# A change to a kernel

A Trainium2 kernel in Tile for eight cores. Each change is traced through the code before it is run; then its result is given, and at the end why.

## The inputs

From the reference program:

~~~python
kernel_name = 'mk_adaln_d1_jaxref_r4_4d9074'
~~~

The reference program's inputs, by name, type and shape, before any split over the cores:

~~~text
L0_attn_x: bfloat16 [4, 1024, 256]
L0_attn_Wq: bfloat16 [256, 256]
L0_attn_Wv: bfloat16 [256, 256]
L0_attn_Wo: bfloat16 [256, 256]
L0_attn_Wg: bfloat16 [256, 256]
L0_attn_beta: bfloat16 [16]
L0_attn_ln_gamma: bfloat16 [256]
L0_attn_ln_beta: bfloat16 [256]
L0_ffn_Wg: bfloat16 [256, 8]
L0_ffn_bg: bfloat16 [8]
L0_ffn_W1: bfloat16 [8, 256, 1024]
L0_ffn_b1: bfloat16 [8, 1024]
L0_ffn_W2: bfloat16 [8, 1024, 256]
L0_ffn_b2: bfloat16 [8, 256]
L0_c: bfloat16 [4, 256]
L0_wmod: bfloat16 [256, 1536]
~~~

## The kernel

This version passes the check below. Parts that the changes do not touch are left out, as marked.

~~~python
import numpy as np
import concourse.bass as bass
from concourse import mybir
from concourse.kernels.custom_comms.operand import get_peer_info
from concourse.libnrt import PhysicalAddress, logical_to_physical_core_id
BF = mybir.dt.bfloat16
F32 = mybir.dt.float32
I32 = mybir.dt.int32
U32 = mybir.dt.uint32
I16 = mybir.dt.int16
ALU = mybir.AluOpType
ACT = mybir.ActivationFunctionType
AX = mybir.AxisListType
D = 256
NT = 4
E = 8
FF = 1024
N0 = 160
NR = N0 - 128
BS = 64
NOV = 3
NBX = 12
W = E * N0
BIG = 512.0
CAP = 1229.0
GROUPS = [list(range(8))]
PIECES = ((0,), (1,), (2,), (3,))
def _rank_pa(arm, r):
    phys = logical_to_physical_core_id(arm.logical - arm.logical % 8 + r, arm.node_id_4)
    return PhysicalAddress.from_phys(phys, node_id=arm.node_id_4)
def input_shard_spec():
    return {
        "L0_attn_x": (("core_a", "core_b"), None, None),
        "L0_c": (("core_a", "core_b"), None),
    }
def _consts():
# ... lines 37 to 46 left out
    for c in range(8):
# ... lines 48 to 50 left out
        for r in range(8):
            core[c, r, 32:160] = 1.0 if r < c else 0.0
    small = np.zeros((128, 32), np.float32)
    small[:, 0:8] = np.arange(8)
# ... lines 55 to 59 left out
def kernel(tc, ins, outs):
    nc = tc.nc
    V, S, G, T = nc.vector, nc.scalar, nc.gpsimd, nc.tensor
# ... lines 63 to 67 left out
    half = nc.sync.snap(pid % 2)
    from contextlib import ExitStack
    with ExitStack() as st:
        cp = st.enter_context(tc.tile_pool(name="const", bufs=1))
        wp = st.enter_context(tc.tile_pool(name="work", bufs=3))
        sta = ExitStack()
        ap = sta.enter_context(tc.tile_pool(name="att", bufs=1))
        ps = sta.enter_context(tc.tile_pool(name="ps", bufs=5, space=bass.MemoryType.PSUM))
        pwarm = sta.enter_context(tc.tile_pool(name="pwarm", bufs=1, space=bass.MemoryType.PSUM))
        psm = sta.enter_context(tc.tile_pool(name="psm", bufs=1, space=bass.MemoryType.PSUM))
        cnt_i = [0]
        cur = [cp]
        def sb(shape, dt=F32, name=None, pool=None):
            pool = pool or cur[0]
            cnt_i[0] += 1
            return pool.tile(shape, dt, name=(name or "t") + str(cnt_i[0]))
        def pst(shape, dt=F32):
            cnt_i[0] += 1
            return ps.tile(shape, dt, tag="g", name="g" + str(cnt_i[0]))
# ... lines 87 to 93 left out
        wz_ps = pwarm.tile([128, 512], F32, name="wz_ps")
        def fill(n):
            for _ in range(n):
                T.matmul(wz_ps[:], lhsT=wz[:, 0:128], rhs=wz[:], start=True, stop=True)
        x_prev = sb([128, NT, D], BF, "xp")
        nc.scalar.dma_start(out=x_prev[:], in_=x_in[0, 0:512, :].rearrange("(i p) d -> p i d", p=128))
# ... lines 100 to 146 left out
        w1 = sb([128, E, 2, FF], BF, "w1")
        w2 = sb([128, E, 8, D], BF, "w2")
        def wload(e):
            nc.sync.dma_start(out=w1[:, e], in_=ins["L0_ffn_W1"][e].rearrange("(k p) f -> p k f", p=128))
            nc.sync.dma_start(out=w2[:, e], in_=ins["L0_ffn_W2"][e].rearrange("(k p) f -> p k f", p=128))
        for e in range(4):
            wload(e)
# ... lines 154 to 156 left out
        G.memset(onecol[:], 1.0 / 256)
        def rstd_of(var_ap, n, floor=False):
            ve = sb([128, n], F32, "ve")
            if floor:
                V.tensor_scalar(out=ve[:], in0=var_ap, scalar1=0.0, scalar2=1e-5, op0=ALU.max, op1=ALU.add)
            else:
                V.tensor_scalar(out=ve[:], in0=var_ap, scalar1=1e-5, scalar2=None, op0=ALU.add)
            r = sb([128, n], F32, "rs")
            G.tensor_tensor(out=r[:], in0=ve[:], in1=mhalf[:, 0:n], op=ALU.pow)
            return r
        def rstd_ms(e2, m, n):
            msq = sb([128, n], F32, "msq")
            V.tensor_tensor(out=msq[:], in0=m, in1=m, op=ALU.mult)
            var = sb([128, n], F32, "var")
            V.tensor_tensor(out=var[:], in0=e2, in1=msq[:], op=ALU.subtract)
            return rstd_of(var[:], n, True)
        def tanh(out, in_, scale):
            S.activation(out=out, in_=in_, func=ACT.Tanh, scale=scale)
        cur[0] = ap
        ET = mybir.EngineType
        man = st.enter_context(ExitStack())
        man.enter_context(tc.manual_schedule(engines={ET.DVE, ET.Activation, ET.Pool, ET.PE}))
        def affine(out, in_, a_, b_, eng=V):
            eng.tensor_scalar(out=out, in0=in_, scalar1=a_, scalar2=b_, op0=ALU.mult, op1=ALU.add)
# ... lines 181 to 192 left out
        def psums(i):
            S.activation(out=junk[:], in_=x_prev[:, i, :], func=ACT.Copy, scale=1.0 / 256, accum_out=xps[:, 0, i : i + 1])
            S.activation(out=junk[:], in_=x_prev[:, i, :], func=ACT.Square, scale=1.0 / 16, accum_out=xps[:, 1, i : i + 1])
        fill(9)
        psums(0)
        stt = sb([128, NT, 6], F32, "st")
        mv = sb([128, NT, 2], F32, "mv")
        r1 = {}
# ... lines 201 to 209 left out
        wt_ps = psm.tile([128, NT, 16], BF, name="wt_ps", tag="sm2")
# ... lines 211 to 217 left out
        mc_ps = psm.tile([128, 32], F32, name="mc_ps", tag="sm")
        for j in range(2):
            T.matmul(mc_ps[:, 12 + j : 13 + j], lhsT=sel16[:, j * 128 : (j + 1) * 128], rhs=lam16[:], start=True, stop=True)
        fill(2)
        def modmm(mc_ps, blks):
            for blk in blks:
                for k in range(2):
                    T.matmul(mc_ps[:, blk : blk + 1], lhsT=wmod[:, k, blk * 128 : (blk + 1) * 128], rhs=sc[:, k : k + 1], start=(k == 0), stop=(k == 1))
# ... lines 226 to 234 left out
        def wtrans(nm):
            wT[nm] = sb([128, 2, D], BF, nm + "T")
            wtp[nm] = pst([128, 2, D], BF)
            for k in range(2):
                for m in range(2):
                    T.transpose(wtp[nm][:, k, m * 128 : (m + 1) * 128], wnat[nm][:, m, k * 128 : (k + 1) * 128], ident)
        def wevac(nm, eng=S):
            if eng is S:
                S.copy(out=wT[nm][:], in_=wtp[nm][:])
            else:
                V.tensor_copy(out=wT[nm][:], in_=wtp[nm][:])
        fill(1)
# ... lines 247 to 258 left out
        def norm(xs_, i, out, r, nm, eng):
            if eng is V:
                V.tensor_scalar(out=out[:, i, :], in0=xs_[:, i, :], scalar1=r, scalar2=nm, op0=ALU.mult, op1=ALU.add)
            else:
                S.activation(out=out[:, i, :], in_=xs_[:, i, :], func=ACT.Identity, scale=r, bias=nm)
        def nmr1(h_):
            t = slice(2 * h_, 2 * h_ + 2)
            V.scalar_tensor_tensor(out=nmr[:, t], in0=mv[:, t, 0], scalar=-1.0, in1=r1[h_][:], op0=ALU.mult, op1=ALU.mult)
        def norm1(i, eng):
            norm(x_own, i, xn, r1[i // 2][:, i % 2 : i % 2 + 1], nmr[:, i : i + 1], eng)
# ... lines 269 to 273 left out
        norm1(0, V)
        rp = rstd_of(varp[:], NT, True)
        norm1(1, V)
        nmr1(1)
# ... lines 278 to 289 left out
        hp_ps = psm.tile([128, 32], F32, name="hp_ps", tag="sm2")
        for k in range(2):
            for i in range(NT):
                T.matmul(hp_ps[:, k * 16 : (k + 1) * 16], lhsT=x_prev[:, i, k * 128 : (k + 1) * 128], rhs=wt[:, 1, i, :], start=(k + i == 0), stop=False, skip_group_check=True)
        for k in range(2):
            for i in range(NT):
                T.matmul(hp_ps[:, k * 16 : (k + 1) * 16], lhsT=mones[:], rhs=wt[:, 2, i, :], start=False, stop=(i == NT - 1), skip_group_check=True)
        hp = sb([128, 2, 16], BF, "hp")
        for k in range(2):
            V.scalar_tensor_tensor(out=hp[:, k, :], in0=hp_ps[:, k * 16 : (k + 1) * 16], scalar=ca1[:, k : k + 1], in1=saw[:, k, :], op0=ALU.mult, op1=ALU.add)
        def proj(nm, j):
            o = pst([128, 512])
            for k in range(2):
                T.matmul(o[:], lhsT=wT[nm][:, k, j * 128 : (j + 1) * 128], rhs=hT[:, k, :], start=(k == 0), stop=(k == 1))
            return o
# ... lines 305 to 307 left out
        cv_ps = psm.tile([128, 2, 16], F32, name="cv_ps", tag="sm")
        for j in range(2):
            for k in range(2):
                T.matmul(cv_ps[:, j, :], lhsT=wT["Wv"][:, k, j * 128 : (j + 1) * 128], rhs=hp[:, k, :], start=(k == 0), stop=(k == 1))
        v_ps.append(proj("Wv", 1))
        carry = sb([128, 2], F32, "carry")
        cvm = sb([128, 2, 16], F32, "cvm")
# ... lines 315 to 335 left out
        def scan(j):
            V.tensor_tensor_scan(out=state[:, j, :], data0=lamc[:, j : j + 1].to_broadcast([128, 512]), data1=v_ps[j][:], initial=carry[:, j : j + 1], op0=ALU.mult, op1=ALU.add)
        scan(0)
        scan(1)
        mc2_ps = psm.tile([128, 12], F32, name="mc2_ps", tag="sm")
# ... lines 341 to 346 left out
        S.copy(out=qs[:, 0, :], in_=q_ps[0][:])
        q_ps.append(proj("Wq", 1))
        modmm(mc2_ps, range(6, 10))
        g_ps.append(proj("Wg", 1))
        S.copy(out=qs[:, 1, :], in_=q_ps[1][:])
        tanh(th[:, 1, :], g_ps[1][:], 0.5)
# ... lines 353 to 365 left out
        for k in range(2):
            for j in range(2):
                T.matmul(yc_ps[j][:], lhsT=(cd if k == j else co), rhs=y[:, k, :], start=(k == 0), stop=(k == 1))
        for j in range(2):
            S.activation(out=yc2[:, j, :], in_=yc_ps[j][:], func=ACT.Square)
# ... lines 371 to 376 left out
        def cmm(t_):
            h_, i = divmod(t_, 2)
            if i == 0:
                cps.append(pst([128, 2, D]))
            T.matmul(cps[h_][:, i, :], lhsT=ident, rhs=x_own[:, t_, :], start=(i == 0), stop=False, skip_group_check=True)
            for k in range(2):
                T.matmul(cps[h_][:, i, :], lhsT=gate[:, k, t_ * 128 : (t_ + 1) * 128], rhs=wogb[:, 1, k, :], start=False, stop=(k == 1), skip_group_check=True)
        cmm(0)
        var_ps = psm.tile([128, NT], F32, name="var_ps", tag="sm2")
        for i in range(NT):
            for k in range(2):
                T.matmul(var_ps[:, i : i + 1], lhsT=yc2[:, k, i * 128 : (i + 1) * 128], rhs=onecol[:], start=(k == 0), stop=(k == 1))
        r2 = rstd_of(var_ps[:], NT)
        for t_ in range(1, NT):
            cmm(t_)
        V.tensor_copy(out=csb[:, 0:2, :], in_=cps[0][:])
        S.copy(out=csb[:, 2:4, :], in_=cps[1][:])
        V.tensor_copy(out=mcol[:, 6:10], in_=mc2_ps[:, 6:10])
        V.tensor_scalar(out=mcol[:, 8:10], in0=mcol[:, 8:10], scalar1=1.0, scalar2=None, op0=ALU.add)
        x1 = sb([128, NT, D], F32, "x1", cp)
        xs = sb([128, 2, NT], F32, "xs")
        for h_ in range(2):
            aps.append(pst([128, 2, D]))
            for i in range(2):
                t_ = 2 * h_ + i
                for k in range(2):
                    T.matmul(aps[h_][:, i, :], lhsT=z[:, k, t_ * 128 : (t_ + 1) * 128], rhs=wogb[:, 0, k, :], start=(k == 0), stop=(k == 1))
        mr_ps = pst([128, D])
        for k in range(2):
            T.matmul(mr_ps[:], lhsT=scb[:, k, :], rhs=wmod[:, k, 1280:1536], start=(k == 0), stop=(k == 1))
        fill(8)
        def x1_of(i):
            V.scalar_tensor_tensor(out=x1[:, i, :], in0=aps[i // 2][:, i % 2, :], scalar=r2[:, i : i + 1], in1=csb[:, i, :], op0=ALU.mult, op1=ALU.add, accum_out=xs[:, 0, i : i + 1])
            S.activation(out=junk[:], in_=x1[:, i, :], func=ACT.Square, scale=1.0 / 16, accum_out=xs[:, 1, i : i + 1])
        cur[0] = cp
        b1c = sb([128, E, 8], F32, "b1c")
        b1p = psm.tile([128, 64], BF, name="b1p", tag="sm2")
        T.transpose(b1p[:], b1n[:], ident[0:64, 0:64])
        xn2 = sb([128, NT, D], BF, "xn2")
        h2T = sb([128, 2, 512], BF, "h2T")
        mm2, r3, nm2 = {}, {}, {}
        def ln2_stats(h_):
            t = slice(2 * h_, 2 * h_ + 2)
            mm2[h_] = sb([128, 2], F32, "mm2")
            V.tensor_scalar(out=mm2[h_][:], in0=xs[:, 0, t], scalar1=-1.0 / 256, scalar2=None, op0=ALU.mult)
            r3[h_] = rstd_ms(xs[:, 1, t], mm2[h_][:], 2)
        def ln2_norm(h_, engs):
            nm2[h_] = sb([128, 2], F32, "nm2")
            V.tensor_tensor(out=nm2[h_][:], in0=mm2[h_][:], in1=r3[h_][:], op=ALU.mult)
            for i, eng in enumerate(engs):
                norm(x1, 2 * h_ + i, xn2, r3[h_][:, i : i + 1], nm2[h_][:, i : i + 1], eng)
            tps = [pst([128, 256], BF), pst([128, 256], BF)]
            for i in range(2):
                for k in range(2):
                    T.transpose(tps[k][:, i * 128 : (i + 1) * 128], xn2[:, 2 * h_ + i, k * 128 : (k + 1) * 128], ident)
            return tps
        def ln2_evac(h_, k, tps):
            c = slice(256 * h_, 256 * h_ + 256)
            if k == 0:
                S.activation(out=h2T[:, 0, c], in_=tps[0][:], func=ACT.Identity, scale=cb1[:, 0:1], bias=sbt[:, 0:1])
            else:
                V.tensor_scalar(out=h2T[:, 1, c], in0=tps[1][:], scalar1=cb1[:, 1:2], scalar2=sbt[:, 1:2], op0=ALU.mult, op1=ALU.add)
        lg_ps = {}
        mx = sb([128, NT, 8], F32, "mx")
        mi = sb([128, NT, 8], U32, "mi")
        def lmm(h_):
            lg_ps[h_] = psm.tile([128, 2, E], F32, name="lg_ps", tag=("sm", "sm2")[h_])
            for n in range(2):
                i = 2 * h_ + n
                T.matmul(lg_ps[h_][:, n, :], lhsT=ones, rhs=bg[:], start=(n == 0), stop=False, skip_group_check=True)
                for k in range(2):
                    T.matmul(lg_ps[h_][:, n, :], lhsT=h2T[:, k, i * 128 : (i + 1) * 128], rhs=wr[:, k, :], start=False, stop=(k == 1), skip_group_check=True)
        def top(h_):
            for n in range(2):
                V.max(out=mx[:, 2 * h_ + n, :], in_=lg_ps[h_][:, n, :])
            for n in range(2):
                V.max_index(out=mi[:, 2 * h_ + n, :], in_max=mx[:, 2 * h_ + n, :], in_values=lg_ps[h_][:, n, :])
        for i in range(NT):
            x1_of(i)
        ln2_stats(0)
        ln2_stats(1)
        S.copy(out=b1c[:].rearrange("p e f -> p (e f)"), in_=b1p[:])
        gbx = sb([128, 3, D], F32, "gbx")
        S.copy(out=gbx[:, 0, :], in_=mr_ps[:])
        ta = ln2_norm(0, (V, S))
        ln2_evac(0, 0, ta)
        fill(1)
        tb = ln2_norm(1, (V, V))
        ln2_evac(0, 1, ta)
        lmm(0)
        for k in range(2):
            ln2_evac(1, k, tb)
        fill(1)
        top(0)
        lmm(1)
        fill(3)
        top(1)
        G.tensor_scalar(out=gbx[:, 1, :], in0=gbx[:, 0, :], scalar1=0.0, scalar2=2.0, op0=ALU.is_ge, op1=ALU.mult)
        G.tensor_scalar(out=gbx[:, 1, :], in0=gbx[:, 1, :], scalar1=-1.0, scalar2=None, op0=ALU.add)
        G.tensor_tensor(out=gbx[:, 2, :], in0=gbx[:, 1, :], in1=gbx[:, 0, :], op=ALU.mult)
        G.tensor_scalar(out=gbx[:, 2, :], in0=gbx[:, 2, :], scalar1=0.25, scalar2=None, op0=ALU.max)
        G.tensor_tensor(out=gbx[:, 0, :], in0=gbx[:, 2, :], in1=gbx[:, 1, :], op=ALU.mult)
        gbrow = gbx[:, 0, :]
        oh = sb([128, NT, 2, E], BF, "oh")
        io8 = small[:, 0:8].unsqueeze(1).unsqueeze(1).to_broadcast([128, NT, 2, E])
        V.tensor_tensor(out=oh[:], in0=mi[:, :, 0:2].unsqueeze(3).to_broadcast([128, NT, 2, E]), in1=io8, op=ALU.is_equal)
        sel = sb([128, NT, E], BF, "sel")
        V.tensor_tensor(out=sel[:], in0=oh[:, :, 0, :], in1=oh[:, :, 1, :], op=ALU.add)
        re_ps = psm.tile([128, NT + 1, E], F32, name="re_ps", tag="sm2")
        for i in range(NT):
            for j in range(i + 1):
                T.matmul(re_ps[:, i, :], lhsT=(ranku if j == i else ones), rhs=sel[:, j, :], start=(j == 0), stop=(j == i))
        for j in range(NT):
            T.matmul(re_ps[:, NT, :], lhsT=ones, rhs=sel[:, j, :], start=(j == 0), stop=(j == NT - 1))
        rank = sb([128, NT + 1, E], F32, "rank")
        V.tensor_copy(out=rank[:], in_=re_ps[:])
        n8 = rank[:, NT, :]
        tot_ps = psm.tile([128, 16], F32, name="tot_ps", tag="sm")
        for i in range(NT):
            T.matmul(tot_ps[:], lhsT=ones, rhs=oh[:, i].rearrange("p k e -> p (k e)"), start=(i == 0), stop=(i == NT - 1))
        fill(1)
        tot = sb([128, 16], F32, "tot")
        S.copy(out=tot[:], in_=tot_ps[:])
        S.copy(out=w1[0:1, 4:8, 0, 0:1], in_=tot[0:1, 0:4].rearrange("p (e o) -> p e o", o=1))
        man.close()
        for e in range(4, E):
            wload(e)
        sta.close()
        pacc = st.enter_context(tc.tile_pool(name="pacc", bufs=1, space=bass.MemoryType.PSUM))
        pg = st.enter_context(tc.tile_pool(name="pg", bufs=1, space=bass.MemoryType.PSUM))
        ph = st.enter_context(tc.tile_pool(name="ph", bufs=2, space=bass.MemoryType.PSUM))
        py = st.enter_context(tc.tile_pool(name="py", bufs=2, space=bass.MemoryType.PSUM))
        pq = st.enter_context(tc.tile_pool(name="pq", bufs=1, space=bass.MemoryType.PSUM))
        xgp = st.enter_context(tc.tile_pool(name="xgp", bufs=5))
        htp = st.enter_context(tc.tile_pool(name="htp", bufs=5))
        allc = sb([8, 16], F32, "allc")
        with tc.collective(replica_groups=GROUPS, shared_outs=[allc[:]], sems=1) as cc:
            (recv,) = cc.sems
            inc_ = cc.remote_dma_broadcast_einops(allc[:], tot[0:1, :], remote_sem=recv, repeat="R p f -> S (R p) f")
            cc.wait_inc(recv, inc_, acquire=[allc[:]])
        Ps = {}
        Pr = sb([128, NT, E * NR], BF, "Pr")
        Po = sb([128, NT, (NOV + 1) * BS], BF, "Po")
        hts = {}
        hto = sb([128, 8, (NOV + 1) * BS], BF, "hto")
        def build(e):
            Ps[e] = xgp.tile([128, NT, N0], BF, name="P")
            for i in range(NT):
                eng = G if i == 3 and e > 1 else V
                eng.tensor_scalar(out=Ps[e][:, i, :], in0=iota[:, 0:N0], scalar1=rank[:, i, e : e + 1], scalar2=None, op0=ALU.is_equal)
            G.tensor_copy(out=Pr[:, :, e * NR : (e + 1) * NR], in_=Ps[e][:, :, 128:N0])
        def gather(key, pv, n):
            gp = pg.tile([128, 2, N0], F32, name="gp")
            gk = [gp[:, 0, 0:n], gp[:, 1, 0:n]]
            if key == 0:
                gk[1] = ph.tile([128, 3, N0], F32, name="h_ps")[:, 0, 0:n]
            xg = xgp.tile([128, 2, N0], BF, name="xg")
            for i in range(NT):
                for k in range(2):
                    T.matmul(gk[k], lhsT=xn2[:, i, k * 128 : (k + 1) * 128], rhs=pv(i), start=(i == 0 and (k == 0 or key == 0)), stop=(i == NT - 1), skip_group_check=True)
                    yield
            for k in range(2):
                if key == 0 and k == 1:
                    S.activation(out=xg[:, k, 0:n], in_=gk[k], func=ACT.Identity, scale=cb1[:, k : k + 1], bias=sbt[:, k : k + 1])
                else:
                    V.tensor_scalar(out=xg[:, k, 0:n], in0=gk[k], scalar1=cb1[:, k : k + 1], scalar2=sbt[:, k : k + 1], op0=ALU.mult, op1=ALU.add)
            xgs[key] = xg
        def up(xg, n, w, bias, out):
            for f in range(8):
                if f % 3 == 0:
                    h_ps = ph.tile([128, 3, N0], F32, name="h_ps")
                for k in range(2):
                    T.matmul(h_ps[:, f % 3, 0:n], lhsT=w(k, f), rhs=xg[:, k, 0:n], start=(f % 3 + k == 0), stop=(k == 1), skip_group_check=True)
                S.activation(out=out(f), in_=h_ps[:, f % 3, 0:n], func=ACT.Gelu_apprx_tanh, bias=bias(f))
                yield
        def run(*gens):
            gens = list(gens)
            while gens:
                for g in list(gens):
                    if next(g, 0) == 0:
                        gens.remove(g)
        xgs = {}
        build(0)
        run(gather(0, lambda i: Ps[0][:, i, :], N0))
        build(1)
        nreg = [None]
        ex, inc = sb([128, E], F32, "ex"), sb([128, E], F32, "inc")
        eji = sb([128, NBX + 1], I32, "eji")
        oe = sb([128, NBX, E], F32, "oe")
        w1o = sb([128, NOV, 2, FF], BF, "w1o")
        w2o = sb([128, NOV, 8, D], BF, "w2o")
        rx = sb([128, NT, E], F32, "rx")
        oc = sb([128, NT, NOV + 1], F32, "oc")
        b1o = sb([128, NOV + 1, 8], F32, "b1o")
        def oregs():
            cmpn = sb([128, E, 8], F32, "cmpn")
            V.tensor_tensor(out=cmpn[:], in0=n8.unsqueeze(2).to_broadcast([128, E, 8]), in1=small[:, 8:16].unsqueeze(1).to_broadcast([128, E, 8]), op=ALU.is_gt)
            nb = sb([128, E], F32, "nb")
            V.tensor_reduce(out=nb[:], in_=cmpn[:], op=ALU.add, axis=AX.X)
            V.tensor_tensor_scan(out=inc[:], data0=onesf[:, 0:8], data1=nb[:], initial=0.0, op0=ALU.mult, op1=ALU.add)
            V.tensor_tensor(out=ex[:], in0=inc[:], in1=nb[:], op=ALU.subtract)
            jio = small[:, 16 : 16 + NBX].unsqueeze(2).to_broadcast([128, NBX, E])
            le = sb([128, NBX, E], F32, "le")
            V.tensor_tensor(out=le[:], in0=inc[:].unsqueeze(1).to_broadcast([128, NBX, E]), in1=jio, op=ALU.is_le)
            ej = sb([128, NBX], F32, "ej")
            V.tensor_reduce(out=ej[:], in_=le[:], op=ALU.add, axis=AX.X)
            V.tensor_scalar(out=eji[:, 0:NBX], in0=ej[:], scalar1=7.0, scalar2=None, op0=ALU.min)
            V.tensor_copy(out=eji[:, NBX : NBX + 1], in_=inc[:, 7:8])
            V.tensor_tensor(out=oe[:], in0=ex[:].unsqueeze(1).to_broadcast([128, NBX, E]), in1=jio, op=ALU.is_le)
            V.tensor_tensor(out=oe[:], in0=oe[:], in1=le[:], op=ALU.subtract)
            for j in range(NOV):
                er = nc.sync.value_load(eji[0:1, j : j + 1], min_val=0, max_val=7)
                nc.sync.dma_start(out=w1o[:, j], in_=ins["L0_ffn_W1"][bass.ds(er, 1), :, :].rearrange("o (k p) f -> p (o k) f", p=128))
                nc.sync.dma_start(out=w2o[:, j], in_=ins["L0_ffn_W2"][bass.ds(er, 1), :, :].rearrange("o (k p) f -> p (o k) f", p=128))
            ex64 = sb([128, E], F32, "ex64")
            V.tensor_scalar(out=ex64[:], in0=ex[:], scalar1=64.0, scalar2=None, op0=ALU.mult)
            V.tensor_tensor(out=rx[:], in0=rank[:, 0:NT, :], in1=ex64[:].unsqueeze(1).to_broadcast([128, NT, E]), op=ALU.add)
            nreg[0] = nc.values_load(eji[0:1, NBX : NBX + 1], min_val=0, max_val=NBX)
        def bsl(j):
            j = min(j, NOV)
            return slice(j * BS, (j + 1) * BS)
        def oprep(j, onehot, rows_):
            t1 = wp.tile([128, NT, E], F32, name="t1")
            V.tensor_tensor(out=t1[:], in0=rows_, in1=onehot.unsqueeze(1).to_broadcast([128, NT, E]), op=ALU.mult)
            V.tensor_reduce(out=oc[:, :, j], in_=t1[:], op=ALU.add, axis=AX.X)
            if j < NOV:
                V.tensor_scalar(out=oc[:, :, j], in0=oc[:, :, j], scalar1=-64.0 * j, scalar2=None, op0=ALU.add)
            t2 = wp.tile([128, 8, E], F32, name="t2")
            V.tensor_tensor(out=t2[:], in0=b1c[:].rearrange("p e f -> p f e"), in1=onehot.unsqueeze(1).to_broadcast([128, 8, E]), op=ALU.mult)
            V.tensor_reduce(out=b1o[:, j, :], in_=t2[:], op=ALU.add, axis=AX.X)
            for i in range(NT):
                V.tensor_scalar(out=Po[:, i, bsl(j)], in0=iota[:, N0 : N0 + BS], scalar1=oc[:, i, j : j + 1], scalar2=None, op0=ALU.is_equal)
        acc_ps = pacc.tile([128, NT, D], F32, name="acc_ps", tag="acc")
        Gt = sb([128, NT, E], BF, "Gt")
        b2g = sb([8, D], BF, "b2g")
        G.tensor_tensor(out=b2g[:], in0=b2[:], in1=gbrow[0:8, :], op=ALU.mult)
        def capacity():
            dlt = sb([128, NT], F32, "dlt")
            V.tensor_tensor(out=dlt[:], in0=mx[:, :, 1], in1=mx[:, :, 0], op=ALU.subtract)
            tg = sb([128, NT], F32, "tg")
            tanh(tg[:], dlt[:], 0.5)
            gk = sb([128, NT, 2], F32, "gk")
            V.tensor_scalar(out=gk[:, :, 0], in0=tg[:], scalar1=-0.5, scalar2=0.5, op0=ALU.mult, op1=ALU.add)
            V.tensor_scalar(out=gk[:, :, 1], in0=tg[:], scalar1=0.5, scalar2=0.5, op0=ALU.mult, op1=ALU.add)
            cu_ps = pq.tile([128, NT + 2, 16], F32, name="cu_ps", tag="ct")
            def ohr(i):
                return oh[:, i, :, :].rearrange("p k e -> p (k e)")
            for i in range(NT):
                for j in range(i + 1):
                    T.matmul(cu_ps[:, i, :], lhsT=(ut if j == i else ones), rhs=ohr(j), start=(j == 0), stop=(j == i))
            T.matmul(cu_ps[:, NT, :], lhsT=core[0:8, 32:160], rhs=allc[:], start=True, stop=True)
            T.matmul(cu_ps[:, NT + 1, 0:8], lhsT=onesf[0:8, 0:128], rhs=allc[:, 0:8], start=True, stop=True)
            off = sb([128, 16], F32, "off")
            V.tensor_copy(out=off[:], in_=cu_ps[:, NT, :])
            V.tensor_tensor(out=off[:, 8:16], in0=off[:, 8:16], in1=cu_ps[:, NT + 1, 0:8], op=ALU.add)
            cu = sb([128, NT, 16], F32, "cu")
            V.tensor_tensor(out=cu[:], in0=cu_ps[:, 0:NT, :], in1=off[:].unsqueeze(1).to_broadcast([128, NT, 16]), op=ALU.add)
            pm = sb([128, NT * 2, E], F32, "pm")
            V.tensor_tensor(out=pm[:].rearrange("p (i k) e -> p i (k e)", k=2), in0=cu[:], in1=oh[:].rearrange("p i k e -> p i (k e)"), op=ALU.mult)
            pos = sb([128, NT * 2], F32, "pos")
            V.tensor_reduce(out=pos[:], in_=pm[:], op=ALU.add, axis=AX.X)
            gkk = sb([128, NT * 2], F32, "gkk")
            V.scalar_tensor_tensor(out=gkk[:], in0=pos[:], scalar=CAP, in1=gk[:].rearrange("p i k -> p (i k)"), op0=ALU.is_lt, op1=ALU.mult)
            ohg = sb([128, NT, 2, E], F32, "ohg")
            V.tensor_tensor(out=ohg[:].rearrange("p i k e -> p (i k) e"), in0=oh[:].rearrange("p i k e -> p (i k) e"), in1=gkk[:].unsqueeze(2).to_broadcast([128, NT * 2, E]), op=ALU.mult)
            V.tensor_tensor(out=Gt[:], in0=ohg[:, :, 0, :], in1=ohg[:, :, 1, :], op=ALU.add)
            gT_ps = pq.tile([8, 512], BF, name="gT_ps", tag="ct")
            for i in range(NT):
                T.transpose(gT_ps[:, i * 128 : (i + 1) * 128], Gt[:, i, :], ident)
            gT = sb([8, 512], BF, "gT")
            V.tensor_copy(out=gT[:], in_=gT_ps[:])
            for i in range(NT):
                T.matmul(acc_ps[:, i, :], lhsT=gT[:, i * 128 : (i + 1) * 128], rhs=b2g[:], start=(i % 2 == 0), stop=False, skip_group_check=True)
        def ctile(pv, n, out):
            ct_ps = pq.tile([128, 512], BF, name="ct_ps", tag="ct")
            for i in range(NT):
                T.transpose(ct_ps[0:n, i * 128 : (i + 1) * 128], pv(i), ident)
                if i % 2:
                    yield
            ct = wp.tile([128, 512], BF, name="ct")
            V.tensor_copy(out=ct[0:n, :], in_=ct_ps[0:n, :])
            out.append(ct)
        def combine(ct, n, y):
            for i in range(NT):
                T.matmul(acc_ps[:, i, :], lhsT=ct[0:n, i * 128 : (i + 1) * 128], rhs=y[0:n, :], start=False, stop=False, skip_group_check=True)
                yield
        def main_down(e):
            o = []
            yield from ctile(lambda i: Ps[e][:, i, 0:128], 128, o)
            yp = py.tile([128, 264], F32, name="yp")
            for i in range(NT):
                T.matmul(yp[:, 256:257], lhsT=Ps[e][:, i, 0:128], rhs=Gt[:, i, e : e + 1], start=(i == 0), stop=(i == NT - 1), skip_group_check=True)
            gs = wp.tile([128, 1], F32, name="gs")
            V.tensor_copy(out=gs[:], in_=yp[:, 256:257])
            yield
            for f in range(8):
                T.matmul(yp[:, 0:256], lhsT=hts[e][:, f, 0:128], rhs=w2[:, e, f, :], start=False, stop=(f == 7), skip_group_check=True)
                yield
            y = wp.tile([128, D], BF, name="ye")
            V.scalar_tensor_tensor(out=y[:], in0=yp[:, 0:256], scalar=gs[:], in1=gbrow, op0=ALU.mult, op1=ALU.mult)
            yield
            yield from combine(o[0], 128, y)
        def cols_down(pv, parts, n, gate):
            o = []
            yield from ctile(pv, n, o)
            yt_ps = py.tile([128, 264], F32, name="yp")
            c = 0
            for h_, w_, w in parts:
                for m in range(2):
                    for f in range(8):
                        T.matmul(yt_ps[:, m * 128 + c : m * 128 + c + w_], lhsT=w(f, m), rhs=h_(f), start=(c + m + f == 0), stop=(f == 7), skip_group_check=True)
                        if f % 4 == 3:
                            yield
                c += w_
            gs = gate(yt_ps)
            yield
            yt = wp.tile([128, 2, 128], BF, name="yt")
            V.tensor_copy(out=yt[:, :, 0:c], in_=yt_ps[:, 0:256].rearrange("p (m c) -> p m c", m=2)[:, :, 0:c])
            yield
            yield
            yr_ps = pq.tile([128, D], BF, name="yr_ps", tag="ct")
            for m in range(2):
                T.transpose(yr_ps[0:c, m * 128 : (m + 1) * 128], yt[:, m, 0:c], ident)
            y = wp.tile([128, D], BF, name="ye")
            V.scalar_tensor_tensor(out=y[0:c, :], in0=yr_ps[0:c, :], scalar=gs[0:c, :], in1=gbrow[0:c, :], op0=ALU.mult, op1=ALU.mult)
            yield
            yield
            yield from combine(o[0], n, y)
        def obl_down(grp, w2f):
            n = BS * len(grp)
            c0 = min(grp[0], NOV) * BS
            parts = [(lambda f, j=j: hto[:, f, bsl(j)], BS, lambda f, m, j=j: w2f(j, f, m)) for j in grp]
            def gate(ps_):
                gv = ps_[0:n, 256:264]
                for i in range(NT):
                    T.matmul(gv, lhsT=Po[:, i, c0 : c0 + n], rhs=Gt[:, i, :], start=False, stop=(i == NT - 1), skip_group_check=True)
                gs = wp.tile([128, 1], F32, name="gs")
                gm = wp.tile([128, E], F32, name="gm")
                for q, j in enumerate(grp):
                    r = slice(q * BS, (q + 1) * BS)
                    V.scalar_tensor_tensor(out=gm[r, :], in0=ps_[r, 256:264], scalar=1.0, in1=oe[r, j, :], op0=ALU.mult, op1=ALU.mult, accum_out=gs[r, :])
                return gs
            return cols_down(lambda i: Po[:, i, c0 : c0 + n], parts, n, gate)
        def rem_down(g):
            es = range(4 * g, 4 * g + 4)
            parts = [(lambda f, x=x: hts[x][:, f, 128:N0], NR, lambda f, m, x=x: w2[:, x, f, m * 128 : (m + 1) * 128]) for x in es]
            def gate(ps_):
                for i in range(NT):
                    T.matmul(ps_[:, 256:260], lhsT=Pr[:, i, g * 128 : (g + 1) * 128], rhs=Gt[:, i, 4 * g : 4 * g + 4], start=False, stop=(i == NT - 1), skip_group_check=True)
                gs = wp.tile([128, 1], F32, name="gs")
                gm = wp.tile([128, E], F32, name="gm")
                V.scalar_tensor_tensor(out=gm[:, 0:4], in0=ps_[:, 256:260], scalar=1.0, in1=small[:, 28:32], op0=ALU.mult, op1=ALU.mult, accum_out=gs[:])
                return gs
            return cols_down(lambda i: Pr[:, i, g * 128 : (g + 1) * 128], parts, 128, gate)
        def w1s(j, k, f):
            return w1o[:, j, k, f * 128 : (f + 1) * 128]
        def w2s(j, f, m):
            return w2o[:, j, f, m * 128 : (m + 1) * 128]
        def main_up(e):
            hts[e] = htp.tile([128, 8, N0], BF, name="ht")
            return up(xgs.pop(e), N0, lambda k, f: w1[:, e, k, f * 128 : (f + 1) * 128], lambda f: b1c[:, e, f : f + 1], lambda f: hts[e][:, f, :])
        def o_up(j, w1f):
            return up(xgs.pop(8 + j), BS, lambda k, f: w1f(j, k, f), lambda f: b1o[:, j, f : f + 1], lambda f: hto[:, f, bsl(j)])
        def o_gather(j):
            return gather(8 + j, lambda i: Po[:, i, bsl(j)], BS)
        units = [0, 1, 2, 3, 8, 4, 9, 5, 10, 6, 7]
        side = []
        def pull(n):
            while n > 0 and side:
                if next(side[0], 0) == 0:
                    side.pop(0)
                else:
                    n -= 1
        held = 14
        for u_i, u in enumerate(units):
            if u == 7:
                last_rem = rem_down(1)
            if u < 6:
                build(u + 2)
            if u == 2:
                for j in range(NOV):
                    oprep(j, oe[:, j, :], rx[:])
            nxt = units[u_i + 1] if u_i + 1 < len(units) else None
            g = iter(())
            if nxt is not None:
                g = o_gather(nxt - 8) if nxt >= 8 else gather(nxt, lambda i: Ps[nxt][:, i, :], N0)
            uu = main_up(u) if u < 8 else o_up(u - 8, w1s)
            for f in range(8):
                next(uu)
                next(g, 0)
                pull(2)
                if u == 7:
                    for _ in range(min(2, held)):
                        next(last_rem)
                        held -= 1
            run(g)
            if u == 0:
                capacity()
            if u == 1:
                oregs()
            if u < 7:
                side.append(main_down(u))
            if u == 5:
                side.append(rem_down(0))
            if u == 9:
                side.append(obl_down([0, 1], w2s))
            if u == 10:
                side.append(obl_down([2], w2s))
        pull(1000)
        d1 = main_down(7)
        for _ in range(3):
            next(d1)
        for _ in range(held + 5):
            next(last_rem)
        for _ in range(9):
            next(d1)
        next(last_rem)
        next(last_rem)
        run(d1, last_rem)
        with tc.If(nreg[0] > NOV):
            exj, incj, rxj = sb([128, E], F32, "exj"), sb([128, E], F32, "incj"), sb([128, NT, E], F32, "rxj")
            V.tensor_scalar(out=exj[:], in0=ex[:], scalar1=float(NOV), scalar2=None, op0=ALU.subtract)
            V.tensor_scalar(out=incj[:], in0=inc[:], scalar1=float(NOV), scalar2=None, op0=ALU.subtract)
            V.tensor_scalar(out=rxj[:], in0=rx[:], scalar1=64.0 * NOV, scalar2=None, op0=ALU.subtract)
            with tc.For_i(0, nreg[0] - NOV):
                lej = wp.tile([128, E], F32, name="lej")
                V.tensor_scalar(out=lej[:], in0=incj[:], scalar1=0.0, scalar2=None, op0=ALU.is_le)
                ejf = wp.tile([128, 1], F32, name="ejf")
                V.tensor_reduce(out=ejf[:], in_=lej[:], op=ALU.add, axis=AX.X)
                ejx = wp.tile([128, 1], I32, name="ejx")
                V.tensor_scalar(out=ejx[:], in0=ejf[:], scalar1=7.0, scalar2=None, op0=ALU.min)
                V.scalar_tensor_tensor(out=oe[:, NOV, :], in0=exj[:], scalar=0.0, in1=lej[:], op0=ALU.is_le, op1=ALU.subtract)
                oprep(NOV, oe[:, NOV, :], rxj[:])
                for t_, d_ in ((exj, 1.0), (incj, 1.0), (rxj, 64.0)):
                    V.tensor_scalar(out=t_[:], in0=t_[:], scalar1=d_, scalar2=None, op0=ALU.subtract)
                er = T.value_load(ejx[0:1, 0:1], min_val=0, max_val=7)
                run(o_gather(NOV))
                run(o_up(NOV, lambda j, k, f: w1[:, bass.ds(er, 1), k, f * 128 : (f + 1) * 128].rearrange("p o f -> p (o f)")))
                run(obl_down([NOV], lambda j, f, m: w2[:, bass.ds(er, 1), f, m * 128 : (m + 1) * 128].rearrange("p o f -> p (o f)")))
        mine = sb([128, NT * D], BF, "mine")
        for i in range(NT):
            V.tensor_tensor(out=mine[:, i * D : (i + 1) * D], in0=acc_ps[:, i, :], in1=x1[:, i, :], op=ALU.add)
        every = sb([128, len(PIECES), 8, NT * D // len(PIECES)], BF, "every")
        out_v = outs[0].rearrange("b (h i p) d -> p i (b h) d", h=2, i=NT, p=128)
        with tc.collective(replica_groups=GROUPS, shared_outs=[every[:]], sems=len(PIECES)) as cc:
            for arm in tc.SwitchCoreId([mybir.EngineType.Pool, mybir.EngineType.SP, mybir.EngineType.Activation]):
                r = arm.logical % 8
                if r:
                    pa = _rank_pa(arm, 0)
                    mask = get_peer_info(arm.pa, pa).peer_dma_mask
                    for q, ii in enumerate(PIECES):
                        i0, i1 = ii[0], ii[-1] + 1
                        cc.remote_dma(
                            every[:, q, r, :],
                            mine[:, i0 * D : i1 * D],
                            remote_sem=cc.sems[q],
                            pid=pa.pnc,
                            routing_id=pa.rid,
                            dma_engine_mask=mask,
                        )
                else:
                    cc.wait_entry_barrier(synchronizes=[every[:]])
                    got = sum(get_peer_info(_rank_pa(arm, x), arm.pa).peer_dma_mask.bit_count() for x in range(1, 8))
                    for i in range(NT):
                        (nc.sync if i % 2 == 0 else nc.scalar).dma_start(out=out_v[:, i, 0, :], in_=mine[:, i * D : (i + 1) * D])
                    for q, ii in enumerate(PIECES):
                        cc.wait_inc(cc.sems[q], got, acquire=[every[:, q]])
                        for n, i in enumerate(ii):
                            eng = nc.sync if q % 2 == 0 else nc.scalar
                            eng.dma_start(out=out_v[:, i, 1:8, :], in_=every[:, q, 1:8, n * D : (n + 1) * D])
~~~

## The check

Each version is built for the chip and then run in the instruction-level simulator with its race detector on. The run must end, and the outputs must be finite and agree with the reference within bounds. A version can fail by a data race, a semaphore race, a deadlock, NaN or inf, wrong values, a read of memory that it has not written, or a refusal by the build. The simulator fills memory that was never written with NaN and refuses most reads of bytes that still belong to an earlier tile. Tile gives a tile its slot at its first write; tiles of one tag take their slots in the order in which the code first writes them, while other ready work may be reordered; a deadlock over slots is found when the kernel is built.

## Change 1, to the kernel above

~~~diff
--- before.py
+++ after.py
@@ -556,6 +556,8 @@
                     if next(g, 0) == 0:
                         gens.remove(g)
         xgs = {}
+        man2 = st.enter_context(ExitStack())
+        man2.enter_context(tc.manual_schedule(engines={ET.Activation, ET.PE}))
         build(0)
         run(gather(0, lambda i: Ps[0][:, i, :], N0))
         build(1)
@@ -626,6 +628,7 @@
                     T.matmul(cu_ps[:, i, :], lhsT=(ut if j == i else ones), rhs=ohr(j), start=(j == 0), stop=(j == i))
             T.matmul(cu_ps[:, NT, :], lhsT=core[0:8, 32:160], rhs=allc[:], start=True, stop=True)
             T.matmul(cu_ps[:, NT + 1, 0:8], lhsT=onesf[0:8, 0:128], rhs=allc[:, 0:8], start=True, stop=True)
+            yield
             off = sb([128, 16], F32, "off")
             V.tensor_copy(out=off[:], in_=cu_ps[:, NT, :])
             V.tensor_tensor(out=off[:, 8:16], in0=off[:, 8:16], in1=cu_ps[:, NT + 1, 0:8], op=ALU.add)
@@ -640,11 +643,13 @@
             ohg = sb([128, NT, 2, E], F32, "ohg")
             V.tensor_tensor(out=ohg[:].rearrange("p i k e -> p (i k) e"), in0=oh[:].rearrange("p i k e -> p (i k) e"), in1=gkk[:].unsqueeze(2).to_broadcast([128, NT * 2, E]), op=ALU.mult)
             V.tensor_tensor(out=Gt[:], in0=ohg[:, :, 0, :], in1=ohg[:, :, 1, :], op=ALU.add)
+            yield
             gT_ps = pq.tile([8, 512], BF, name="gT_ps", tag="ct")
             for i in range(NT):
                 T.transpose(gT_ps[:, i * 128 : (i + 1) * 128], Gt[:, i, :], ident)
             gT = sb([8, 512], BF, "gT")
             V.tensor_copy(out=gT[:], in_=gT_ps[:])
+            yield
             for i in range(NT):
                 T.matmul(acc_ps[:, i, :], lhsT=gT[:, i * 128 : (i + 1) * 128], rhs=b2g[:], start=(i % 2 == 0), stop=False, skip_group_check=True)
         def ctile(pv, n, out):
@@ -664,16 +669,17 @@
             o = []
             yield from ctile(lambda i: Ps[e][:, i, 0:128], 128, o)
             yp = py.tile([128, 264], F32, name="yp")
-            for i in range(NT):
-                T.matmul(yp[:, 256:257], lhsT=Ps[e][:, i, 0:128], rhs=Gt[:, i, e : e + 1], start=(i == 0), stop=(i == NT - 1), skip_group_check=True)
+            for f in range(8):
+                T.matmul(yp[:, 0:256], lhsT=hts[e][:, f, 0:128], rhs=w2[:, e, f, :], start=(f == 0), stop=(f == 7), skip_group_check=True)
+                yield
+            for i in range(NT):
+                T.matmul(yp[:, 256:257], lhsT=Ps[e][:, i, 0:128], rhs=Gt[:, i, e : e + 1], start=False, stop=(i == NT - 1), skip_group_check=True)
             gs = wp.tile([128, 1], F32, name="gs")
             V.tensor_copy(out=gs[:], in_=yp[:, 256:257])
-            yield
-            for f in range(8):
-                T.matmul(yp[:, 0:256], lhsT=hts[e][:, f, 0:128], rhs=w2[:, e, f, :], start=False, stop=(f == 7), skip_group_check=True)
-                yield
             y = wp.tile([128, D], BF, name="ye")
             V.scalar_tensor_tensor(out=y[:], in0=yp[:, 0:256], scalar=gs[:], in1=gbrow, op0=ALU.mult, op1=ALU.mult)
+            yield
+            yield
             yield
             yield from combine(o[0], 128, y)
         def cols_down(pv, parts, n, gate):
@@ -748,6 +754,8 @@
                 else:
                     n -= 1
         held = 14
+        cap = capacity()
+        plan = {(1, 4): 1, (1, 7): 1, (2, 1): 1, (2, 3): 1}
         for u_i, u in enumerate(units):
             if u == 7:
                 last_rem = rem_down(1)
@@ -761,20 +769,22 @@
             if nxt is not None:
                 g = o_gather(nxt - 8) if nxt >= 8 else gather(nxt, lambda i: Ps[nxt][:, i, :], N0)
             uu = main_up(u) if u < 8 else o_up(u - 8, w1s)
+            if u == 0:
+                side.append(main_down(0))
             for f in range(8):
                 next(uu)
                 next(g, 0)
-                pull(2)
+                pull(1 if u < 2 else 2)
+                if (u, f) in plan:
+                    next(cap, 0)
                 if u == 7:
                     for _ in range(min(2, held)):
                         next(last_rem)
                         held -= 1
             run(g)
-            if u == 0:
-                capacity()
             if u == 1:
                 oregs()
-            if u < 7:
+            if 0 < u < 7:
                 side.append(main_down(u))
             if u == 5:
                 side.append(rem_down(0))
@@ -784,15 +794,16 @@
                 side.append(obl_down([2], w2s))
         pull(1000)
         d1 = main_down(7)
-        for _ in range(3):
+        for _ in range(2):
             next(d1)
-        for _ in range(held + 5):
+        for _ in range(held + 6):
             next(last_rem)
         for _ in range(9):
             next(d1)
         next(last_rem)
         next(last_rem)
         run(d1, last_rem)
+        man2.close()
         with tc.If(nreg[0] > NOV):
             exj, incj, rxj = sb([128, E], F32, "exj"), sb([128, E], F32, "incj"), sb([128, NT, E], F32, "rxj")
             V.tensor_scalar(out=exj[:], in0=ex[:], scalar1=float(NOV), scalar2=None, op0=ALU.subtract)
~~~

### Trace

1. The diff, hunk by hunk.
 - `man2` opens a manual schedule for Activation and PE before `build(0)`.
 - `capacity()` gains three `yield` lines and becomes a generator. It touches `cu_ps` and `gT_ps` (pool pq, tag "ct", one slot), `Gt`, `gT` and `acc_ps`.
 - `main_down` moves the eight down matmuls (`yp[:, 0:256]`) ahead of the four gate matmuls (`yp[:, 256:257]`, reading `Gt`). `start=True` moves to f=0, and there are now three yields before `combine`.
 - `cap = capacity()` and `plan` set the steps at (1,4), (1,7), (2,1) and (2,3).
 - `main_down(0)` is appended to `side` before the loop of unit 0. The pull is 1 for u < 2. The plain `capacity()` call goes, and the later append covers 0 < u < 7.
 - The tail takes 2 steps of `d1`, not 3, and `held + 6` of `last_rem`, not `held + 5`. `man2.close()` comes before `tc.If`.

2. The `start` flags in `main_down`. `yp` is [128, 264] F32, 1056 bytes, so it fits one 2 KiB bank. The f=0 matmul with `start=True` clears the bank's written bits and writes columns 0..255. The first gate matmul has `start=False` on column 256, whose bit is clear, so it overwrites; i=1..3 accumulate. By the Trainium skill's PSUM page, `first_mm` only on the first matmul of the bank is one of the two sound idioms for groups in disjoint columns. This hunk is sound in its flags.

3. Steps of `main_down(0)`, counted by `next`.
 - `ctile` yields after i=1 and i=3: nexts 1 and 2.
 - Next 3 emits the `ct` copy, then the f=0 matmul and its yield. Next 10 emits f=7.
 - Next 11 resumes after the f=7 yield and emits `rhs=Gt[:, i, e : e + 1]`, four times, then `gs`, `y` and a yield.
 - Nexts 12 and 13 stop at the other two yields. Nexts 14, 15, 16 and 17 are `combine` i=0..3.

4. When these nexts happen. `pull(1 if u < 2 else 2)` counts a yield as one, since `next(side[0], 0)` returns None and `None == 0` is false. `side` holds `main_down(0)` from before the f loop of u=0.
 - u=0, f=0..7: nexts 1..8. Next 3 falls at f=2 and reads `hts[0][:, 0]`, written by `next(uu)` at f=0. Next 8 reads index 5 at f=7. The hidden values are in time.
 - u=1, f=0: next 9, down f=6. f=1: next 10, down f=7.
 - u=1, f=2: next 11, the gate matmuls that read `Gt`.

5. Who has written `Gt` by (1,2)? Its only writer is `V.tensor_tensor(out=Gt[:], in0=ohg[:, :, 0, :], ...)` in `capacity`. `cap = capacity()` executes no body line. The first `next(cap, 0)` is at (1,4) and runs only to the yield after the `cu_ps` matmuls. The second, at (1,7), runs from `off` through the `Gt` write. At (1,2) no line has written `Gt`. Could an earlier tile lend the name? `Gt = sb([128, NT, E], BF, "Gt")` is made once from `cp`, with no memset and no copy. Could reordering save it? PE is manually scheduled in this region, and dependencies follow traced accesses: the read comes first, so the later DVE write is ordered behind it as write-after-read. Nothing makes the read wait for the write. The four gate matmuls of expert 0 read a tile whose first write has not happened, and which therefore has no slot yet.

6. A second place: `acc_ps`. Capacity's opening matmuls carry `start=(i % 2 == 0)` and are emitted by the fourth step, at (2,3). Expert 0's `combine` runs at nexts 14..17, that is (1,5), (1,6), (1,7) and (2,0), with `start=False`. Those sums go into banks that no group has opened. The `start` at (2,3) then clears the written bits and overwrites columns of i=0 and i=2; with the bits cleared over each whole bank, i=1 and i=3 overwrite too. Expert 0's share is lost as well. `acc_ps` is [128, 4, 256] F32, 1 KiB per i, so two i per bank, consistent with `i % 2`.

7. Does the single "ct" slot lock up in program order? `cu_ps` is first written at (1,4). The last "ct" tile before it is expert 0's `ct_ps`, whose copy was emitted at next 3. `cu_ps` is last read in the DVE part at (1,7). At (2,0), next 17 ends the combine, and at (2,0) or (2,1) `main_down(1)` begins: the pull of two at (2,0) takes next 17, pops at the end of the generator and takes step 1 of `main_down(1)`. At (2,1) steps 2 and 3 emit its `ct` copy before the plan's step writes `gT_ps`. `gT_ps`'s copy is emitted at the end of the third plan step's resume, before its yield. Every release precedes the next first write, so no slot cycle shows here.

8. The tail. `last_rem` has 2 + 16 yields before its gate. Unit 7 takes 14, so `held` is 0; six more reach next 20, which covers the gate at 19 and the `yt` copy at 20. `d1` with 2 + 9 nexts reaches its gate and `y` at next 11. Its `ct` copy is emitted at its next 3, before `yr_ps` is written at next 22 of `last_rem`. `py` has two slots for `d1` and `last_rem`. By then `Gt` is long written. This place closes.

9. Is the failure of step 5 certain? Its counts are compile-time Python, the same on every schedule. What shows first is a matmul reading never-written `Gt`: a refusal of the read when it is met, or NaN from untouched memory. The tile has no slot before its first write, so the read itself is the first thing at fault; NaN in an output would be a consequence. The `acc_ps` loss in step 6 would show later as wrong values. The builder refusing it by another name is possible but less likely. The forecast is a read of memory never written, at unit 1, f=2.

Verdict before the run: it reads memory that it has not written, or goes out of bounds (chance of passing: 3 in 100).

### Result

The version deadlocked.

~~~text
concourse.bass_interp.DeadlockException: Deadlock detected!
Tile ht_1289 (needed by I-1293, InstActivation from kernel.py::550) is waiting for a slot of tag 'ht' (without tag= or offset=, a tile's tag is its name) of pool 'htp' (bufs=5); all of that tag's slots are held by ht_1034, ht_1173, ht_700, ht_760, ht_950.
If the tiles on a line above must be live at the same time, raise bufs= for their tag or give some of them another tag.
Core 0, ins I-1301, InstMatmult from kernel.py::549 deadlocked waiting for instruction I-1293, InstActivation from kernel.py::550 to complete in instruction I-1301
Core 0, ins I-1302, InstMatmult from kernel.py::549 deadlocked waiting for instruction I-1293, InstActivation from kernel.py::550 to complete in instruction I-1302
Core 0, ins I-1302, InstMatmult from kernel.py::549 deadlocked waiting for instruction I-1301, InstMatmult from kernel.py::549 to start in instruction I-1302
Core 0, ins I-1303, InstActivation from kernel.py::550 deadlocked waiting for instruction I-1302, InstMatmult from kernel.py::549 to complete in instruction I-1303
Core 0, ins I-1303, InstActivation from kernel.py::550 deadlocked waiting for instruction I-1293, InstActivation from kernel.py::550 to start in instruction I-1303
Core 0, ins I-1304, InstMatmult from kernel.py::536 deadlocked waiting for instruction I-1302, InstMatmult from kernel.py::549 to start in instruction I-1304
Core 0, ins I-1305, InstMatmult from kernel.py::658 deadlocked waiting for instruction I-1304, InstMatmult from kernel.py::536 to start in instruction I-1305
Core 0, ins I-1306, InstMatmult from kernel.py::658 deadlocked waiting for instruction I-1305, InstMatmult from kernel.py::658 to start in instruction I-1306
Core 0, ins I-1308, InstTensorCopy from kernel.py::662 deadlocked waiting for instruction I-1306, InstMatmult from kernel.py::658 to complete in instruction I-1308
Core 0, ins I-1308, InstTensorCopy from kernel.py::662 deadlocked waiting for instruction I-1305, 
~~~

## Trying a fix

`ht_1289` is unit 5's `ht`: the five holders are the tiles of experts 0 to 4. Experts 0 to 3 are still to be read by `rem_down(0)`, which `if u == 5:` appends only after unit 5. `manual_schedule` with `ET.PE`, added by the change, fixes emission order, so PE stays behind unit 5's gelu, and those matmuls can never free a slot. The printed message is cut. A repair must emit a last reader of `ht` 0 before unit 5 writes. Appending after unit 3 does so within `bufs=5`; the old place would need seven slots. Behind this, steps 5 and 6 hold: expert 0 reads `Gt` at (1,2) and combines from (1,5), before capacity's matching steps. Moving `plan` one unit earlier mends both.

~~~diff
--- before.py
+++ after.py
@@ -756,5 +756,5 @@
         held = 14
         cap = capacity()
-        plan = {(1, 4): 1, (1, 7): 1, (2, 1): 1, (2, 3): 1}
+        plan = {(0, 4): 1, (0, 7): 1, (1, 1): 1, (1, 3): 1}
         for u_i, u in enumerate(units):
             if u == 7:
@@ -787,5 +787,5 @@
             if 0 < u < 7:
                 side.append(main_down(u))
-            if u == 5:
+            if u == 3:
                 side.append(rem_down(0))
             if u == 9:
~~~

`rem_down(0)` takes 12 steps in unit 4 and 15 in unit 9, so `ht` 0, 1 and 2 are free before units 5, 6 and 7 write. `Gt` is written at (0,7) and `acc_ps` opened at (1,3), ahead of nexts 11 and 14. In unit 7 both transpose steps of each "ct" tile stay adjacent. No memory is added. The risk is another PE order cycle that the first one hid; the counts show none. Chance of passing: 84 in 100.

The patched version passed the check.

The run confirms that both edits together build and pass; it tests neither alone, and the patched version was not run on a chip. The patch cures the fault: `rem_down(0)` is emitted before unit 5 with the same five slots, and `Gt` and `acc_ps` are written before their users. It gives up the old place of `rem_down(0)` and starts capacity in unit 0, so PE meets the `allc` matmuls earlier in its order. No other place to mend shows. The try's "must" is too strict: more slots would also break the cycle, and with five slots the last reader has to stand only ahead of the first PE instruction that waits for unit 5's gelu.

## Why change 1 failed

The rule comes from the message and the code: under a fixed engine order, the last reader of a slot's old tile must not stand behind the write that waits for that slot, or behind an instruction that waits for that write. Before the change the same five slots and the same append passed, because PE was free to reorder and ready `rem_down(0)` matmuls could overtake unit 5. The old `main_down` helped: its first write of `yp` was a gate matmul that reads no `ht`. In the changed order the first write of expert 5's `yp` reads unit 5's `ht`, and `rem_down(0)` at its old place takes its "yp" tile after that one, so a free PE order alone would not have opened the cycle again. For `Gt` and `acc_ps` the rule is that a dependency follows traced program order, so a read emitted before the write never waits for it. The plain `capacity()` call after unit 0 stood before every `main_down` and protected both.

On a chip. The build stops while the instructions are being ordered, so no program exists and nothing reaches a chip.

The trace in hindsight. Step 7 tested slots only for tag "ct" and closed with "no slot cycle shows here". No step visited `htp`, though step 1 listed `man2`, and step 5 used the fixed PE order only for `Gt`. Step 8 looked at `py` as well. Counting six `htp.tile` calls up to expert 5 against `bufs=5`, then finding `rem_down(0)` appended after unit 5's loop, shows the cycle.

The counts of steps 5 and 6 hold, but both name later faults that no run shows alone. The error, in step 9, was ranking them first: the slot cycle stops the build, before any read is simulated.

The patched version has neither: `Gt` is written at (0,7) and read from (1,2), and `acc_ps` is opened at (1,3), ahead of the first `combine` at (1,5).

To carry over. When a change puts PE and Activation under a manual schedule, count for every rotating tag in the region the first writes against `bufs`, and check that no old tile's last reader stands behind the write that needs its slot, or behind an instruction that waits for that write. Check the order of first writes in the other tags that the reader needs as well.
